# A change to a kernel

A Trainium2 kernel in raw Bass. Each change is traced through the code before it is run; then its result is given, and at the end why.

## The inputs

From the reference program:

~~~python
kernel_name = 'mk_conv_preact_d4_conv_nchw64_2818c5'
~~~

The reference program's inputs, by name, type and shape:

~~~text
x: float32 [8, 64, 96, 96]
L0_conv_W_qkv: float32 [384, 64]
L0_conv_W_out: float32 [64, 128]
L0_conv_b_out: float32 [64]
L0_conv_gamma: float32 [64]
L0_conv_beta: float32 [64]
L1_conv_W_off: float32 [128, 64, 3, 3]
L1_conv_W_conv: float32 [64, 64, 3, 3]
L1_conv_b_conv: float32 [64]
L2_conv_weight: float32 [64, 64, 3, 3]
L2_conv_bias: float32 [64]
L3_conv_weight: float32 [64, 64, 3, 3]
L3_conv_bias: float32 [64]
L3_conv_cm_weight: float32 [27, 72, 3, 3]
L3_conv_cm_bias: float32 [27]
~~~

## The kernel

This version passes the check below. Parts that the changes do not touch are left out, as marked.

~~~python
from contextlib import ExitStack
import concourse.bass as bass
from concourse import mybir
ALU = mybir.AluOpType
ACT = mybir.ActivationFunctionType
AX = mybir.AxisListType
F32 = mybir.dt.float32
I32 = mybir.dt.int32
C = 64
HW = 96
TOK = HW * HW
PAD1 = HW + 2
PAD2 = HW + 4
CHUNK = 1024
NCHUNK = TOK // CHUNK
TILES = TOK // 128
ROWS = 4
RT = HW // ROWS
RN = ROWS * HW
KK = 9
R = 2
DROWS = 8
DN = DROWS * HW
GROUPS = TILES // 2
STEPS = 4
GN = 256
NG = 2
META = 4 * (KK + 4 * KK)
TAB_W = HW + 3
TAB_H = HW + 2
TAB = TAB_H * TAB_W
DIRECTIONS = ((0, 1), (1, -1), (1, 0), (1, 1))
PLANE = 20 * 512
CUT = 80
PIECES = PAD2 * PAD2 // CUT
CREDIT = 8
EPS = 1e-5
G_NORM = NCHUNK
G_TAPS = (G_NORM + 1, G_NORM + 1 + 12)
G_CONV = (G_TAPS[1] + 6, G_TAPS[1] + 10)
assert G_CONV[1] + 4 == GROUPS
PLACES = {0: ((), (), (), (), (), ()),
          1: (((0, 0),), (), ((0, 1),), ((0, 2),), ((0, 3),), ((0, None),)),
          2: (((0, 0), (0, 1)), ((0, 2),), ((0, 3),), ((0, None), (1, 0), (1, 1)), ((1, 2), (1, 3)), ((1, None),))}
CONV_PLACES = ((0,), (1,), (2,), (3,), (), (None,))
FAR_BITS = 0x40000000
assert R == 2
class Chain:
    def __init__(self, engine, sem):
        self.engine, self.sem, self.count, self.before = engine, sem, 0, None
    def after(self):
        if self.before is not None:
            self.engine.wait_ge(*self.before)
            self.before = None
        return self.engine
    def own(self, instruction):
        instruction.then_inc(self.sem, 1)
        self.count += 1
        self.before = (self.sem, self.count)
        return self.before
    def named(self, instruction, sem, value):
        instruction.then_inc(sem, 1)
        self.before = (sem, value)
        return self.before
    def at(self, earlier):
        self.engine.wait_ge(*earlier)
        return self.engine
    def restart(self):
        if self.before is not None:
            self.after()
            self.engine.sem_inc(self.sem, 1)
        if self.count:
            self.engine.sem_clear(self.sem)
        self.count = 0
def build(nc, x, Wqkv, Wout, b_out, gamma, beta, Woff, Wconv, b_conv, W2, b2, W3, b3, Wcm, bcm, out):
    NB = x.shape[0]
    NP = NB // 2
    xin = x.rearrange("b c h w -> (b c) (h w)")
    xout = out.rearrange("b c h w -> (b c) (h w)")
    with ExitStack() as ctx:
        def sb(name, shape, dt=F32):
            return ctx.enter_context(nc.sbuf_tensor(name, shape, dt))
        def dram(name, shape):
            return nc.dram_tensor(name, shape, F32, kind="Internal").ap()
        def sem(name):
            s = ctx.enter_context(nc.semaphore(name))
            sems.append(s)
            return s
# ... lines 89 to 95 left out
        R1 = sb("region1", [128, PAD2 * PAD2])
        R2 = sb("region2", [128, PAD1 * PAD1])
        T = sb("work", [128, 13 * DN])
        ident = sb("ident", [128, 128])
# ... lines 100 to 107 left out
        wout = sb("wout", [128, C])
        woff = sb("woff", [128, 2, KK, 128])
        wconv = sb("wconv", [128, KK, 128])
        w2 = sb("w2", [128, KK, 128])
        wcm = sb("wcm", [128, KK, 54])
        wcs = sb("wcs", [128, 3, 54])
        w3 = sb("w3", [128, 5, C])
        chan = sb("chan", [128, 6])
        bcm_sb = sb("bcm_sb", [64, 1])
        neg_y = sb("neg_y", [128, HW])
# ... lines 118 to 135 left out
        G = sb("gathered_corners", [128, NG, KK, 4 * C])
        V = sb("sampled", [128, 2, KK * C])
        VT = sb("sampled_by_channel", [128, 2, 5, GN])
        res = sb("res", [128, GN])
        ob = sb("ob", [128, GN])
        ps = ctx.enter_context(nc.psum_tensor("ps", [128, 8, 512], F32))
# ... lines 142 to 147 left out
        m_mm, m_cp, t1_mm, t1_cp, at_mm, at_cp, y_mm, y_cp = map(sem, (
            "m_mm", "m_cp", "t1_mm", "t1_cp", "at_mm", "at_cp", "y_mm", "y_cp"))
        y_scaled, x1_ready, x1_stored, xn1_ready = map(sem, ("y_scaled", "x1_ready", "x1_stored", "xn1_ready"))
        off_mm, off_read, hats_x, hats_y, hat_used, u_max, max_tr, deformed = map(sem, (
            "off_mm", "off_read", "hats_x", "hats_y", "hat_used", "u_max", "max_tr", "deformed"))
        x1_back, conv_mm, conv_added = map(sem, ("x1_back", "conv_mm", "conv_added"))
        xn2_ready, c2_mm, c2_added = map(sem, ("xn2_ready", "c2_mm", "c2_added"))
        x3_stored, xn3_ready = sem("x3_stored"), sem("xn3_ready")
        n_copied, n_squared, n_tr, tab_cp, borders, cst_zeroed = map(sem, (
            "n_copied", "n_squared", "n_tr", "tab_cp", "borders", "cst_zeroed"))
# ... lines 158 to 168 left out
        weighted, transposed, vt_copied, proj_done, group_added, res_loaded, out_stored = map(sem, (
            "weighted", "transposed", "vt_copied", "proj_done", "group_added", "res_loaded", "out_stored"))
# ... lines 171 to 173 left out
        pad1_2 = R2[:, :].rearrange("p (h w) -> p h w", w=PAD1)
# ... lines 175 to 178 left out
        u_, v_ = T[:, 0:DN], T[:, DN:2 * DN]
# ... lines 180 to 182 left out
        omT = T[:, 0:TILES * 54].rearrange("p (t j) -> p t j", j=54)
        cst = [T[:, 3888 + i * 576:3888 + (i + 1) * 576].rearrange("p (h w) -> p h w", w=HW) for i in range(2)]
        omt = [T[0:54, 5040 + i * RN:5040 + (i + 1) * RN] for i in range(2)]
        nst = [T[:, i * RN:(i + 1) * RN] for i in range(2)]
        pr = [T[:, (2 + 5 * i) * RN:(7 + 5 * i) * RN].rearrange("p (k n) -> p k n", k=5) for i in range(2)]
        cs = [T[0:10, (12 + i) * RN:(13 + i) * RN] for i in range(2)]
        dots = T[0:PIECES, 6000:6000 + 8 * CUT]
        norm2 = T[0:PIECES, 6000 + 8 * CUT:6000 + 18 * CUT]
        def rows(v):
            return v.rearrange("p (h w) -> p h w", w=HW)
        def setup():
# ... lines 194 to 198 left out
            s_qkv = R1[:, 4800:4800 + 3 * 128].rearrange("p (j i c) -> p j i c", j=3, i=2)
            s_out = R1[0:C, 5200:5328]
            w2sum = R1[0:C, 5400:5409]
            w2rep = R1[0:C, 5412:5412 + KK * 64].rearrange("p (k m) -> p k m", k=KK)
            s_w3t = R1[0:C, 6000:6576].rearrange("p (k c) -> p k c", k=KK)
            s_cmt = R1[0:27, 6600:6600 + KK * 2 * C].rearrange("p (k i c) -> p k i c", k=KK, i=2)
            s_offt = R2[:, 0:1152].rearrange("p (k i c) -> p k i c", k=KK, i=2)
# ... lines 206 to 233 left out
            with nc.Block() as block:
                @block.sync
                def _(sp):
                    for dst, src in loads:
                        sp.dma_start(dst, src).then_inc(setup_dma, 16)
                    sp.wait_ge(setup_v, 1)
                    for dst, src in stores:
                        sp.dma_start(dst, src).then_inc(setup_a, 16)
                    sp.wait_ge(setup_a, 16 * len(stores))
# ... lines 243 to 245 left out
                    def band(m, size, value, width=128):
                        chain.own(chain.after().memset(m, value))
                        v = m.rearrange("p (g d) -> p g d", d=size)
                        chain.own(chain.after().affine_select(out=v, in_=v, pattern=[[-size, width // size], [0, size]],
                                                              compare_op=ALU.is_ge, fill=0.0, base=0, channel_multiplier=1))
                        chain.own(chain.after().affine_select(out=v, in_=v, pattern=[[size, width // size], [0, size]],
                                                              compare_op=ALU.is_ge, fill=0.0, base=size - 1, channel_multiplier=-1))
# ... lines 253 to 268 left out
                POOL_OPS = 15 + 6
# ... lines 270 to 292 left out
                def _(v):
# ... lines 294 to 302 left out
                    for a in range(2 * R + 1):
                        chain.own(chain.after().memset(taps[:, a:a + 1], float(R - a)))
                    chain.own(chain.after().memset(taps[:, 2 * R + 1:2 * R + 2], 1.0))
                    chain.own(chain.after().memset(w2[:].rearrange("p a b -> p (a b)"), 0.0))
                    chain.own(chain.after().memset(sel[:].rearrange("p a b -> p (a b)"), 0.0))
                    for i in range(2):
                        for k in range(4):
                            chain.own(chain.after().memset(sel[64 * i:64 * i + 64, k, 4 * i + k:4 * i + k + 1], 1.0))
                        chain.own(chain.after().memset(sel[64 * i:64 * i + 64, 4, 8 + i:9 + i], 1.0))
                    v.wait_ge(setup_pool, POOL_OPS)
# ... lines 313 to 326 left out
                    chain.own(chain.after().tensor_copy(s_w3t, s_w3.rearrange("p (c k) -> p k c", k=KK)))
                    chain.own(chain.after().tensor_copy(wv[:, :], s_qkv[:, 2, 0, :]))
                    chain.own(chain.after().tensor_reduce(w2sum, s_w2.rearrange("p (c k) -> p k c", k=KK), AX.X, ALU.add))
                    chain.own(chain.after().tensor_copy(w2rep, w2sum.unsqueeze(2).to_broadcast([C, KK, 64])))
                    chain.after()
                    v.nop().then_inc(setup_v, 1)
                    for q, (src, cols, copies) in enumerate(steps):
# ... lines 334 to 338 left out
                    q = len(steps)
                    v.wait_ge(setup_pe, q + 1)
                    chain.own(chain.after().memset(wcs[:, :, :], 0.0))
                    for k in range(KK):
                        for i in range(2):
                            chain.own(chain.after().tensor_copy(w2[64 * i:64 * i + 64, k, 64 * i:64 * i + 64],
                                                                ps[64 * i:64 * i + 64, k // 8, 64 * (k % 8):64 * (k % 8) + 64]))
                    chain.after()
                    v.nop().then_inc(setup_v, 1)
                @block.tensor
                def _(pe):
                    pe.wait_ge(setup_pool, POOL_OPS)
                    pe.wait_ge(setup_v, 2)
                    for q, (src, cols, copies) in enumerate(steps):
                        if q >= 8:
                            pe.wait_ge(setup_v, 2 + q - 7)
                        m = src.shape[1]
                        pe.matmul(ps[0:m, q % 8, 0:cols], src, ident[0:cols, 0:cols], start=True, stop=True).then_inc(setup_pe, 1)
                    pe.wait_ge(setup_v, 2 + len(steps))
                    for k in range(KK):
                        for i in range(2):
                            mm = pe.matmul(ps[64 * i:64 * i + 64, k // 8, 64 * (k % 8):64 * (k % 8) + 64], w2rep[:, k, :],
                                           ident[0:C, 0:C], start=True, stop=True, tile_position=(0, 64 * i))
                    mm.then_inc(setup_pe, 1)
            cm = Wcm
            pieces = []
# ... lines 365 to 375 left out
                def _(sp):
                    with nc.allow_non_contiguous_dma(reason="a few hundred words, once"):
                        for dst, src in pieces:
                            sp.dma_start(dst, src).then_inc(res_loaded, 16)
                    sp.wait_ge(res_loaded, 16 * len(pieces))
            with nc.Block() as block:
                @block.sync
                def _(sp):
                    for s in sems:
                        sp.sem_clear(s)
        def program(block, p, prepare, sample):
# ... lines 387 to 404 left out
            def conv_rhs(view, border, r, dy, dx, count=ROWS):
                return view[:, bass.ds(r + (border + dy), count), border + dx:border + dx + HW]
# ... lines 407 to 409 left out
                    def load_meta(g, slot):
                        sp.dma_start(metas[:, slot, :], meta_before[:, bass.ds(g * META, META)]).then_inc(meta_loaded[slot], 16)
                    def group(g, e, last):
                        sp.dma_start(res[:, :], x3_before[:, bass.ds(g * GN, GN)]).then_inc(res_loaded, 16)
                        if not last:
                            sp.wait_ge(weighted, g * STEPS + CREDIT)
                            load_meta(g + 1, 1 - e)
                        sp.wait_ge(group_added, g + 2)
                        sp.dma_start(out_before[:, bass.ds(g * GN, GN)], ob[:, :]).then_inc(out_stored, 16)
# ... lines 419 to 490 left out
            def _(v):
                ch = Chain(v, dve_own)
                def group_norm(q, tiles, eps, affine=False):
                    ch.own(ch.after().bn_aggr(mv, bst[:, 0:tiles, :].rearrange("p t s -> p (t s)")))
                    ch.own(ch.after().tensor_tensor(tmp1, mv[:, 0:1], mv[:, 0:1], ALU.mult))
                    ch.own(ch.after().tensor_tensor(st2[:, 1:2], mv[:, 1:2], tmp1, ALU.add))
                    ch.named(ch.after().tensor_copy(st2[:, 0:1], mv[:, 0:1]), gn_in, q + 1)
                    v.wait_ge(gn_avg, q + 1)
                    ch.own(ch.after().tensor_copy(gm, ps[:, 0, 0:2]))
                    ch.own(ch.after().tensor_tensor(tmp1, gm[:, 0:1], gm[:, 0:1], ALU.mult))
                    ch.own(ch.after().tensor_tensor(tmp1, gm[:, 1:2], tmp1, ALU.subtract))
                    ch.named(ch.after().tensor_scalar(var, tmp1, 0.0, eps, ALU.max, ALU.add), gn_var, q + 1)
                    v.wait_ge(gn_sd, q + 1)
                    ch.own(ch.after().reciprocal(scale, sd))
                    if affine:
                        ch.own(ch.after().tensor_tensor(scale, scale, c_gamma, ALU.mult))
                    ch.own(ch.after().scalar_tensor_tensor(out=shift, in0=gm[:, 0:1], scalar=-1.0, in1=scale, op0=ALU.mult, op1=ALU.mult))
                    if affine:
                        ch.own(ch.after().tensor_tensor(shift, shift, c_beta, ALU.add))
                    ch.after()
                    v.nop().then_inc(gn_ready, 1)
                def zero_border(view, border, side):
                    ch.own(ch.after().memset(view[:, 0:border, :], 0.0))
                    ch.own(ch.after().memset(view[:, side - border:side, :], 0.0))
                    ch.own(ch.after().memset(view[:, border:side - border, 0:border], 0.0))
                    ch.own(ch.after().memset(view[:, border:side - border, side - border:side], 0.0))
                def weigh(g, slot, s):
                    b = s % NG
                    v.wait_ge(gathered[b], g * (KK * 16 * STEPS // NG) + KK * 16 * (s // NG + 1))
                    Gs = G[:, b].rearrange("p k (q c) -> p (k q) c", c=C)
                    w = metas[:, slot, STEPS * KK + s * 4 * KK:STEPS * KK + (s + 1) * 4 * KK] if isinstance(slot, int) else \
                        metas[:].rearrange("p e m -> p (e m)")[:, bass.ds(slot * META + (STEPS * KK + s * 4 * KK), 4 * KK)]
                    ch.own(ch.after().tensor_tensor(Gs, Gs, w.unsqueeze(2).to_broadcast([128, 4 * KK, C]), ALU.mult))
                    G2 = G[:, b]
                    ch.own(ch.after().tensor_tensor(G2[:, :, 0:2 * C], G2[:, :, 0:2 * C], G2[:, :, 2 * C:4 * C], ALU.add))
                    v.wait_ge(transposed, g * STEPS + (s + 1))
                    ch.named(ch.after().tensor_tensor(V[:, s % 2].rearrange("p (k c) -> p k c", c=C), G2[:, :, 0:C], G2[:, :, C:2 * C], ALU.add),
                              weighted, g * STEPS + (s + 1 + CREDIT))
                def finish(g):
                    v.wait_ge(proj_done, g * 2 + 4)
                    v.wait_ge(res_loaded, g * 16 + 16)
                    v.wait_ge(out_stored, g * 16 + 16)
                    ch.named(ch.after().scalar_tensor_tensor(out=ob[:, :], in0=ps[:, 7, 0:GN], scalar=c_b3, in1=res[:, :], op0=ALU.add, op1=ALU.add),
                              group_added, g + 2)
                def steps_of(g, slot, steps):
                    if sample:
                        for s in steps:
                            if s is None:
                                finish(g)
                            else:
                                weigh(g, slot, s)
                for s_, count in ((y_cp, 1), (off_read, 1), (hat_used, 2), (conv_added, 2), (c2_added, 2),
                                  (n_tr, 2), (tab_put[0], 32), (tab_put[1], 32), (cos_mm, 2),
                                  (cos_cp, 2), (cos_put[0], 16), (cos_put[1], 16), (om_mm, 2), (om_cp, 2), (om_tr, 2),
                                  (om_tcp, 2), (weighted, CREDIT), (transposed, 2), (vt_copied, 1), (proj_done, 2),
# ... lines 546 to 559 left out
                def stage(c):
                    ch.named(ch.after().tensor_scalar(xs, R1[:, bass.ds(c * CHUNK, CHUNK)], scale, shift, ALU.mult, ALU.add),
                              staged, c + 1)
                def chunk(c, last):
# ... lines 564 to 577 left out
                        ch.own(ch.after().tensor_reduce(ksum[:, i], ek4[:, i], AX.X, ALU.add))
                        ch.own(ch.after().reciprocal(kmax[:, i], ksum[:, i]))
                        ch.named(ch.after().tensor_tensor(ek4[:, i], ek4[:, i], wide(kmax[:, i]), ALU.mult), k_norm, c * 2 + (i + 1))
                    steps_of(c, slot, (2, 3))
                    v.wait_ge(q_exp, c * 2 + 2)
                    ch.own(ch.after().reciprocal(sumq[:, 2:4], sumq[:, 0:2]))
                    v.wait_ge(m_mm, c * 2 + 2)
# ... lines 585 to 595 left out
                            ch.own(ins)
                        else:
                            ch.named(ins, at_cp, c + 1)
                    if not last:
                        v.wait_ge(y_mm, c + 1)
                        stage(c + 1)
                    v.wait_ge(y_cp, c + 2)
                    for i in range(2):
                        ch.own(ch.after().bn_stats(small[:, 16 + 6 * i:22 + 6 * i], R2[:, bass.ds(c * CHUNK + 512 * i, 512)]))
# ... lines 605 to 631 left out
                for e in range(2):
                    with v.Fori(0, 6) as j:
                        t = j + 6 * e
                        y0 = j * DROWS + 48 * e
                        def place(at):
                            for gi, s in PLACES[tiles_groups[e]][at]:
                                if e == 0:
                                    steps_of(j * 2 + (G_TAPS[0] + gi), (G_TAPS[0] + gi) % 2, (s,))
                                else:
                                    steps_of(j + G_TAPS[1], (j + G_TAPS[1]) % 2, (s,))
                        off = ps[:, 0:4, 0:RN].rearrange("p b (n d) -> p b n d", d=2)
                        ny_b = neg_y[:, bass.ds(y0, DROWS)].unsqueeze(2).to_broadcast([128, DROWS, HW])
                        u3, v3 = rows(u_), rows(v_)
                        v.wait_ge(off_mm, t + 1)
                        four = lambda a: a.rearrange("p (b n) -> p b n", b=4)
                        ch.own(ch.after().tensor_copy(four(u_), off[:, :, :, 0]))
                        ch.named(ch.after().tensor_copy(four(v_), off[:, :, :, 1]), off_read, t + 2)
                        ch.own(ch.after().tensor_tensor(u3, u3, ny_b, ALU.max))
                        ch.own(ch.after().tensor_tensor(v3, v3, nx_b, ALU.max))
                        ch.own(ch.after().scalar_tensor_tensor(out=u3, in0=ny_b, scalar=float(HW - 1), in1=u3, op0=ALU.add, op1=ALU.min))
                        ch.own(ch.after().scalar_tensor_tensor(out=v3, in0=nx_b, scalar=float(HW - 1), in1=v3, op0=ALU.add, op1=ALU.min))
                        ch.named(ch.after().tensor_reduce(mx, T[:, 0:2 * DN], AX.X, ALU.max, apply_absolute_value=True), u_max, t + 1)
# ... lines 654 to 657 left out
                        def product(ia, ib, to, earlier):
                            src = pad2_1[:, bass.ds(y0 + (2 + ia - R), DROWS), 2 + ib - R:2 + ib - R + HW]
                            if ia == 0:
                                v.wait_ge(hats_x, t * 5 + (ib + 1))
                            return ch.own(ch.at(earlier).tensor_tensor(rows(to), rows(hx[:, ib]), src, ALU.mult))
                        def add(to, other, earlier):
                            return ch.own(ch.at(earlier).tensor_tensor(to, to, other, ALU.add))
# ... lines 665 to 715 left out
                        ch.before = None
                        v.sem_clear(dve_own)
                        ch.count = 0
                v.wait_ge(x1_back, 16)
                with v.Fori(0, 4) as j:
                    for e in range(6):
                        t = j * 6 + e
                        steps_of(j + G_CONV[0], (j + G_CONV[0]) % 2, CONV_PLACES[e])
                        v.wait_ge(conv_mm, t + 1)
                        xt = R1[:, bass.ds(t * RN, RN)]
                        ch.own(ch.after().scalar_tensor_tensor(out=xt, in0=ps[:, e % 2, 0:RN], scalar=c_conv, in1=xt, op0=ALU.add, op1=ALU.add))
# ... lines 727 to 729 left out
                    ch.restart()
                group_norm(3, RT, EPS)
                ch.restart()
                with v.Fori(0, 4) as j:
                    for e in range(6):
                        t = j * 6 + e
                        steps_of(j + G_CONV[1], (j + G_CONV[1]) % 2, CONV_PLACES[e])
                        v.wait_ge(c2_mm, t + 1)
                        xt = R1[:, bass.ds(t * RN, RN)]
                        ch.own(ch.after().scalar_tensor_tensor(out=xt, in0=ps[:, e % 2, 0:RN], scalar=c_b2, in1=xt, op0=ALU.add, op1=ALU.add))
# ... lines 740 to 772 left out
                M = TILES * KK
# ... lines 774 to 778 left out
                def each(f):
                    for i in range(2):
                        f(i)
# ... lines 782 to 815 left out
            def _(act):
                ch = Chain(act, act_own)
                def affine(out, in_):
                    return nc.scalar.activation(out, in_, ACT.Identity, bias=shift, scale=scale)
                def root(q):
                    act.wait_ge(gn_var, q + 1)
                    nc.scalar.activation(sd, var, ACT.Sqrt).then_inc(gn_sd, 1)
                def turned(g, s):
                    t2, i = s // 2, s % 2
                    if t2 == 0:
                        act.wait_ge(proj_done, g * 2 + (i + 1))
                    act.wait_ge(transposed, g * STEPS + (s + 3))
                    nc.scalar.copy(VT[:, i, 0:4, 128 * t2:128 * t2 + 128], ps[:, 5, :].rearrange("p (k n) -> p k n", k=4))
                    nc.scalar.copy(VT[0:64, i, 4, 128 * t2:128 * t2 + 128], ps[0:64, 6, 0:128]).then_inc(vt_copied, 1)
                def steps_of(g, steps):
                    if sample:
                        for s in steps:
                            if s is not None:
                                turned(g, s)
# ... lines 835 to 841 left out
                with act.Fori(0, NCHUNK) as c:
# ... lines 843 to 853 left out
                    for i in range(2):
                        act.wait_ge(q_tr, c * 2 + (i + 1))
                        nc.scalar.copy(half(eqT, i), bank2(i)).then_inc(q_cp, 1)
                    steps_of(c, (2, 3))
                    act.wait_ge(y_mm, c + 1)
                    nc.scalar.activation(R2[:, bass.ds(c * CHUNK, CHUNK)], bank2(1), ACT.Identity, bias=c_out).then_inc(y_cp, 1)
                root(1)
                act.wait_ge(gn_ready, 2)
                for c in range(NCHUNK):
                    w = slice(c * CHUNK, c * CHUNK + CHUNK)
# ... lines 864 to 867 left out
                act.wait_ge(gn_ready, 3)
                affine(pad2_1[:, 2:2 + HW, 2:2 + HW], rows(x_flat2)).then_inc(xn1_ready, 1)
                steps_of(G_NORM, range(STEPS))
                for e in range(2):
                    with act.Fori(0, 6) as j:
                        t = j + 6 * e
                        def place(at):
                            for gi, s in PLACES[tiles_groups[e]][at]:
                                steps_of(j * 2 + (G_TAPS[0] + gi) if e == 0 else j + G_TAPS[1], (s,))
# ... lines 877 to 898 left out
                root(3)
                act.wait_ge(gn_ready, 4)
                affine(pad1_2[:, 1:1 + HW, 1:1 + HW], rows(x_flat1)).then_inc(xn2_ready, 1)
                with act.Fori(0, 4) as j:
                    steps_of(j + G_CONV[1], range(STEPS))
                root(4)
                act.wait_ge(gn_ready, 5)
                act.dma_start(x3p, x_flat1).then_inc(x3_stored, 16)
                affine(pad1_2[:, 1:1 + HW, 1:1 + HW], rows(x_flat1)).then_inc(xn3_ready, 1)
                act.wait_ge(xn3_ready, 1)
                ch.after()
                ch.own(nc.scalar.copy(carry[:, :, :], zero[0:HW, 0:2 * C].rearrange("p (i c) -> p i c", i=2)))
                ch.restart()
                def feed(t, e):
                    here = pad1_2[:, bass.ds(t * ROWS + 1, ROWS), 1:1 + HW]
                    act.wait_ge(n_tr, t + 1)
                    act.wait_ge(cos_mm, t + 1)
                    nc.scalar.copy(rows(nst[e]), here).then_inc(n_copied, 1)
                    nc.scalar.activation(rows(pr[e][:, 4]), here, ACT.Square).then_inc(n_squared, 1)
                def tabulate(t, e, puts):
# ... lines 919 to 957 left out
            def _(pe):
                def group_mean(q, matrix):
                    pe.wait_ge(gn_in, q + 1)
                    pe.matmul(ps[:, 0, 0:2], matrix, st2[:, :], start=True, stop=True).then_inc(gn_avg, 1)
                def project(i):
                    for k in range(5):
                        mm = pe.matmul(ps[64 * i:64 * i + 64, 7, 0:GN], w3[:, k, :], VT[:, i, k, :], start=k == 0, stop=k == 4,
                                       tile_position=(0, 64 * i))
                    mm.then_inc(proj_done, 1)
                def turn(g, s):
                    pe.wait_ge(weighted, g * STEPS + (s + 1 + CREDIT))
                    pe.wait_ge(vt_copied, g * STEPS + (s + 1))
                    for k in range(4):
                        pe.transpose(ps[:, 5, 128 * k:128 * k + 128], V[:, s % 2, 128 * k:128 * k + 128], ident[:, :])
                    pe.transpose(ps[0:64, 6, 0:128], V[:, s % 2, 512:576], ident[:, :]).then_inc(transposed, 1)
                    if s >= STEPS - 2:
                        pe.wait_ge(vt_copied, g * STEPS + (s + 2))
                        if s == STEPS - 2:
                            pe.wait_ge(group_added, g + 1)
                        project(s % 2)
                def steps_of(g, steps):
                    if sample:
                        for s in steps:
                            if s is not None:
                                turn(g, s)
# ... lines 983 to 987 left out
                with pe.Fori(0, NCHUNK) as c:
                    pe.wait_ge(staged, c + 1)
                    for i in range(2):
                        if i == 1:
                            pe.wait_ge(y_cp, c + 1)
                        for t in range(8):
                            q = i * 8 + t
                            mm = pe.matmul(ps[:, q // 4, 128 * (q % 4):128 * (q % 4) + 128], xs[:, 128 * t:128 * t + 128],
                                           wk[:, i, :], start=True, stop=True)
                        mm.then_inc(k_mm, 1)
                    steps_of(c, (0,))
                    for i in range(2):
                        pe.wait_ge(k_sub, c * 2 + (i + 1))
                        for h in range(2):
                            mm = pe.matmul(ps[:, 2 * i + h, :], wq[:, i, :], xs[:, 512 * h:512 * h + 512], start=True, stop=True)
                        mm.then_inc(q_mm, 1)
                    steps_of(c, (1,))
                    for i in range(2):
                        pe.wait_ge(q_exp, c * 2 + (i + 1))
                        for q in range(8 * i, 8 * i + 8):
                            mm = pe.transpose(ps[:, q // 4, 128 * (q % 4):128 * (q % 4) + 128], eq[:, 128 * q:128 * q + 128], ident[:, :])
                        mm.then_inc(q_tr, 1)
                    steps_of(c, (2,))
                    for i in range(2):
                        pe.wait_ge(q_cp, c * 2 + (i + 1))
                        pe.wait_ge(k_norm, c * 2 + (i + 1))
                        for t in range(8):
                            q = slice(128 * (8 * i + t), 128 * (8 * i + t) + 128)
                            mm = pe.matmul(ps[:, 4, 128 * i:128 * i + 128], eqT[:, q], ek[:, q], start=t == 0, stop=t == 7)
                        mm.then_inc(m_mm, 1)
                    steps_of(c, (3,))
                    pe.wait_ge(m_cp, c * 2 + 2)
                    for i in range(2):
                        mm = pe.matmul(ps[:, 4, 256 + 64 * i:320 + 64 * i], m_bd[:, i, :], wout[:, :], start=True, stop=True)
                    mm.then_inc(t1_mm, 1)
                    pe.wait_ge(t1_cp, c + 1)
                    for i in range(2):
                        mm = pe.matmul(ps[64 * i:64 * i + 64, 4, 384:448], wv[:, :], t1_sb[:, i, :], start=True, stop=True,
                                       tile_position=(0, 64 * i))
                    mm.then_inc(at_mm, 1)
                    pe.wait_ge(at_cp, c + 1)
                    for h in range(2):
                        mm = pe.matmul(ps[:, 2 + h, :], at_bd[:, :], xs[:, 512 * h:512 * h + 512], start=True, stop=True)
                    mm.then_inc(y_mm, 1)
                group_mean(1, oct_avg[:, :])
                group_mean(2, pair_avg[:, :])
                steps_of(G_NORM, range(STEPS))
                pe.wait_ge(borders, 1)
                pe.wait_ge(xn1_ready, 1)
                def offset_bank(e, j, b):
                    for k in range(KK):
                        mm = pe.matmul(ps[:, b, 0:RN], woff[:, e, k, :], conv_rhs(pad2_1, 2, j * 16 + 4 * b, k // 3 - 1, k % 3 - 1),
                                       start=k == 0, stop=k == KK - 1)
                    if b == 3:
                        mm.then_inc(off_mm, 1)
                def offset_tile(e, j, following):
                    t = j + 6 * e
                    pe.wait_ge(u_max, t + 1)
                    pe.matmul(ps[0:1, 4, 0:128], mx, ident[:, :], start=True, stop=True).then_inc(max_tr, 1)
                    for at in range(6):
                        for gi, s in PLACES[tiles_groups[e]][at]:
                            steps_of(j * 2 + (G_TAPS[0] + gi) if e == 0 else j + G_TAPS[1], (s,))
                        if at < 4 and following is not None:
                            if at == 0:
                                pe.wait_ge(off_read, t + 2)
                            offset_bank(*following, at)
                for b in range(4):
# ... lines 1055 to 1058 left out
                    offset_tile(e, 5, (1, 0) if e == 0 else None)
                pe.wait_ge(deformed, 12)
                pe.wait_ge(borders, 2)
                def conv(added, done, weights, flip, g0):
                    with pe.Fori(0, 4) as j:
                        for e in range(6):
                            pe.wait_ge(added, j * 6 + (e + 1))
                            for k in range(KK):
                                dy, dx = flip * (k // 3 - 1), flip * (k % 3 - 1)
                                mm = pe.matmul(ps[:, e % 2, 0:RN], weights[:, k, :], conv_rhs(pad1_2, 1, (j * 6 + e) * ROWS, dy, dx),
                                               start=k == 0, stop=k == KK - 1)
                            mm.then_inc(done, 1)
                            steps_of(j + g0, CONV_PLACES[e])
                conv(conv_added, conv_mm, wconv, 1, G_CONV[0])
                group_mean(3, pair_avg[:, :])
                pe.wait_ge(xn2_ready, 1)
                conv(c2_added, c2_mm, w2, -1, G_CONV[1])
                group_mean(4, pair_avg[:, :])
                with pe.Fori(0, RT // 2) as j:
                    for e in range(2):
# ... lines 1079 to 1083 left out
                        for k in range(5):
                            mm = pe.matmul(ps[0:10, e, 0:RN], sel[:, k, :], pr[e][:, k, :], start=k == 0, stop=k == 4)
                        mm.then_inc(cos_mm, 1)
                        for r in range(ROWS):
                            mm = pe.transpose(ps[0:HW, 2 + e, 128 * r:128 * r + 128], nst[e][:, HW * r:HW * r + HW], ident[:, :])
# ... lines 1089 to 1108 left out
        def stage(p, prepare, sample):
            with nc.Block() as block:
                program(block, p, prepare, sample)
            with nc.Block() as block:
                @block.sync
                def _(sp):
                    for s in sems:
                        if s not in gathered:
                            sp.sem_clear(s)
                @block.gpsimd
                def _(pool):
                    if sample:
                        for s in gathered:
                            pool.wait_ge(s, KK * 16 * STEPS // NG * GROUPS)
                        pool.dma_reset(range(gathered[0].num, gathered[-1].num + 1))
                        for s in gathered:
                            pool.sem_clear(s)
# ... lines 1126 to 1130 left out
_INS = ["x", "L0_conv_W_qkv", "L0_conv_W_out", "L0_conv_b_out", "L0_conv_gamma", "L0_conv_beta", "L1_conv_W_off",
        "L1_conv_W_conv", "L1_conv_b_conv", "L2_conv_weight", "L2_conv_bias", "L3_conv_weight", "L3_conv_bias",
        "L3_conv_cm_weight", "L3_conv_cm_bias"]
def kernel(**inputs):
# ... lines 1135 to 1140 left out
    for name in _INS:
        a = _np.ascontiguousarray(inputs[name])
        arrays[f"in_{name}_dram"] = a
        args.append(nc.dram_tensor(f"in_{name}_dram", a.shape, _mybir.dt.from_np(a.dtype), kind="ExternalInput").ap())
    out = nc.dram_tensor("out_0_dram", inputs["x"].shape, _mybir.dt.float32, kind="ExternalOutput").ap()
# ... lines 1146 to 1149 left out
~~~

## The check

Each version is built for the chip and then run in the instruction-level simulator with its race detector on. The run must end, and the outputs must be finite and agree with the reference within bounds. A version can fail by a data race, a semaphore race, a deadlock, NaN or inf, wrong values, a read of memory that it has not written, or a refusal by the build. The simulator fills memory that was never written with NaN and refuses most reads of bytes that still belong to an earlier tile. The race detector takes semaphore waits and drains, with what follows from them, as order. Queue order serves between TensorE's matmuls and transposes, except in the row-tile case below; on another engine it does not order a compute instruction's write after an earlier compute instruction's read, whatever the distance. It also counts as data races, when nothing orders them, two engines on one PSUM bank and 32-partition quadrant, reads included; two matmuls from different row tiles of one tiling mode into one bank and quadrant; and two Pool instructions in which different Q7 cores both read or both write the same 16 partitions, the cores being counted from each operand's start partition. A wait on an engine's compute instruction covers its earlier compute instructions. Most reads of SBUF or PSUM bytes last written under another tensor's name are refused, padding included.

## Change 1, to the kernel above

~~~diff
--- before.py
+++ after.py
@@ -43,6 +43,7 @@
           1: (((0, 0),), (), ((0, 1),), ((0, 2),), ((0, 3),), ((0, None),)),
           2: (((0, 0), (0, 1)), ((0, 2),), ((0, 3),), ((0, None), (1, 0), (1, 1)), ((1, 2), (1, 3)), ((1, None),))}
 CONV_PLACES = ((0,), (1,), (2,), (3,), (), (None,))
+SUM_PLACES = ((0,), (), (), (1,), (), (), (2,), (), (3,), (), (), (None,))
 FAR_BITS = 0x40000000
 assert R == 2
 class Chain:
@@ -108,7 +109,8 @@
         wout = sb("wout", [128, C])
         woff = sb("woff", [128, 2, KK, 128])
         wconv = sb("wconv", [128, KK, 128])
-        w2 = sb("w2", [128, KK, 128])
+        w2 = sb("w2", [6, 3, 128])
+        sum_to = sb("sum_to", [128, 3, 6])
         wcm = sb("wcm", [128, KK, 54])
         wcs = sb("wcs", [128, 3, 54])
         w3 = sb("w3", [128, 5, C])
@@ -151,7 +153,7 @@
         off_mm, off_read, hats_x, hats_y, hat_used, u_max, max_tr, deformed = map(sem, (
             "off_mm", "off_read", "hats_x", "hats_y", "hat_used", "u_max", "max_tr", "deformed"))
         x1_back, conv_mm, conv_added = map(sem, ("x1_back", "conv_mm", "conv_added"))
-        xn2_ready, c2_mm, c2_added = map(sem, ("xn2_ready", "c2_mm", "c2_added"))
+        xn2_ready, c2_sum, c2_copied, c2_mm, c2_added = map(sem, ("xn2_ready", "c2_sum", "c2_copied", "c2_mm", "c2_added"))
         x3_stored, xn3_ready = sem("x3_stored"), sem("xn3_ready")
         n_copied, n_squared, n_tr, tab_cp, borders, cst_zeroed = map(sem, (
             "n_copied", "n_squared", "n_tr", "tab_cp", "borders", "cst_zeroed"))
@@ -183,6 +185,7 @@
         omT = T[:, 0:TILES * 54].rearrange("p (t j) -> p t j", j=54)
         cst = [T[:, 3888 + i * 576:3888 + (i + 1) * 576].rearrange("p (h w) -> p h w", w=HW) for i in range(2)]
         omt = [T[0:54, 5040 + i * RN:5040 + (i + 1) * RN] for i in range(2)]
+        sums = T[0:6, 0:PAD1 * HW].rearrange("p (h w) -> p h w", w=HW)
         nst = [T[:, i * RN:(i + 1) * RN] for i in range(2)]
         pr = [T[:, (2 + 5 * i) * RN:(7 + 5 * i) * RN].rearrange("p (k n) -> p k n", k=5) for i in range(2)]
         cs = [T[0:10, (12 + i) * RN:(13 + i) * RN] for i in range(2)]
@@ -199,7 +202,7 @@
             s_qkv = R1[:, 4800:4800 + 3 * 128].rearrange("p (j i c) -> p j i c", j=3, i=2)
             s_out = R1[0:C, 5200:5328]
             w2sum = R1[0:C, 5400:5409]
-            w2rep = R1[0:C, 5412:5412 + KK * 64].rearrange("p (k m) -> p k m", k=KK)
+            w2rep = R1[0:C, 5412:5412 + 36].rearrange("p (r i m) -> p r i m", r=3, i=2)
             s_w3t = R1[0:C, 6000:6576].rearrange("p (k c) -> p k c", k=KK)
             s_cmt = R1[0:27, 6600:6600 + KK * 2 * C].rearrange("p (k i c) -> p k i c", k=KK, i=2)
             s_offt = R2[:, 0:1152].rearrange("p (k i c) -> p k i c", k=KK, i=2)
@@ -303,9 +306,12 @@
                     for a in range(2 * R + 1):
                         chain.own(chain.after().memset(taps[:, a:a + 1], float(R - a)))
                     chain.own(chain.after().memset(taps[:, 2 * R + 1:2 * R + 2], 1.0))
-                    chain.own(chain.after().memset(w2[:].rearrange("p a b -> p (a b)"), 0.0))
+                    chain.own(chain.after().memset(sum_to[:].rearrange("p a b -> p (a b)"), 0.0))
+                    chain.own(chain.after().memset(w2rep[:, :, :, :], 0.0))
                     chain.own(chain.after().memset(sel[:].rearrange("p a b -> p (a b)"), 0.0))
                     for i in range(2):
+                        for q in range(3):
+                            chain.own(chain.after().memset(sum_to[64 * i:64 * i + 64, q, 2 * q + i:2 * q + i + 1], 1.0))
                         for k in range(4):
                             chain.own(chain.after().memset(sel[64 * i:64 * i + 64, k, 4 * i + k:4 * i + k + 1], 1.0))
                         chain.own(chain.after().memset(sel[64 * i:64 * i + 64, 4, 8 + i:9 + i], 1.0))
@@ -327,7 +333,8 @@
                     chain.own(chain.after().tensor_copy(s_w3t, s_w3.rearrange("p (c k) -> p k c", k=KK)))
                     chain.own(chain.after().tensor_copy(wv[:, :], s_qkv[:, 2, 0, :]))
                     chain.own(chain.after().tensor_reduce(w2sum, s_w2.rearrange("p (c k) -> p k c", k=KK), AX.X, ALU.add))
-                    chain.own(chain.after().tensor_copy(w2rep, w2sum.unsqueeze(2).to_broadcast([C, KK, 64])))
+                    for i in range(2):
+                        chain.own(chain.after().tensor_copy(w2rep[:, :, i, i:6:2], w2sum.rearrange("p (r q) -> p r q", r=3)))
                     chain.after()
                     v.nop().then_inc(setup_v, 1)
                     for q, (src, cols, copies) in enumerate(steps):
@@ -339,10 +346,7 @@
                     q = len(steps)
                     v.wait_ge(setup_pe, q + 1)
                     chain.own(chain.after().memset(wcs[:, :, :], 0.0))
-                    for k in range(KK):
-                        for i in range(2):
-                            chain.own(chain.after().tensor_copy(w2[64 * i:64 * i + 64, k, 64 * i:64 * i + 64],
-                                                                ps[64 * i:64 * i + 64, k // 8, 64 * (k % 8):64 * (k % 8) + 64]))
+                    chain.own(chain.after().tensor_copy(w2[:].rearrange("p r m -> p (r m)"), ps[0:6, 0, 0:RN]))
                     chain.after()
                     v.nop().then_inc(setup_v, 1)
                 @block.tensor
@@ -355,10 +359,8 @@
                         m = src.shape[1]
                         pe.matmul(ps[0:m, q % 8, 0:cols], src, ident[0:cols, 0:cols], start=True, stop=True).then_inc(setup_pe, 1)
                     pe.wait_ge(setup_v, 2 + len(steps))
-                    for k in range(KK):
-                        for i in range(2):
-                            mm = pe.matmul(ps[64 * i:64 * i + 64, k // 8, 64 * (k % 8):64 * (k % 8) + 64], w2rep[:, k, :],
-                                           ident[0:C, 0:C], start=True, stop=True, tile_position=(0, 64 * i))
+                    for q in range(6):
+                        mm = pe.matmul(ps[0:6, 0, 64 * q:64 * q + 64], w2rep[:, q // 2, q % 2, :], ident[0:C, 0:C], start=True, stop=True)
                     mm.then_inc(setup_pe, 1)
             cm = Wcm
             pieces = []
@@ -539,7 +541,7 @@
                                 finish(g)
                             else:
                                 weigh(g, slot, s)
-                for s_, count in ((y_cp, 1), (off_read, 1), (hat_used, 2), (conv_added, 2), (c2_added, 2),
+                for s_, count in ((y_cp, 1), (off_read, 1), (hat_used, 2), (conv_added, 2), (c2_copied, 2), (c2_added, 2),
                                   (n_tr, 2), (tab_put[0], 32), (tab_put[1], 32), (cos_mm, 2),
                                   (cos_cp, 2), (cos_put[0], 16), (cos_put[1], 16), (om_mm, 2), (om_cp, 2), (om_tr, 2),
                                   (om_tcp, 2), (weighted, CREDIT), (transposed, 2), (vt_copied, 1), (proj_done, 2),
@@ -578,7 +580,7 @@
                         ch.own(ch.after().tensor_reduce(ksum[:, i], ek4[:, i], AX.X, ALU.add))
                         ch.own(ch.after().reciprocal(kmax[:, i], ksum[:, i]))
                         ch.named(ch.after().tensor_tensor(ek4[:, i], ek4[:, i], wide(kmax[:, i]), ALU.mult), k_norm, c * 2 + (i + 1))
-                    steps_of(c, slot, (2, 3))
+                    steps_of(c, slot, (2,))
                     v.wait_ge(q_exp, c * 2 + 2)
                     ch.own(ch.after().reciprocal(sumq[:, 2:4], sumq[:, 0:2]))
                     v.wait_ge(m_mm, c * 2 + 2)
@@ -596,6 +598,7 @@
                             ch.own(ins)
                         else:
                             ch.named(ins, at_cp, c + 1)
+                    steps_of(c, slot, (3,))
                     if not last:
                         v.wait_ge(y_mm, c + 1)
                         stage(c + 1)
@@ -643,11 +646,12 @@
                         ny_b = neg_y[:, bass.ds(y0, DROWS)].unsqueeze(2).to_broadcast([128, DROWS, HW])
                         u3, v3 = rows(u_), rows(v_)
                         v.wait_ge(off_mm, t + 1)
-                        four = lambda a: a.rearrange("p (b n) -> p b n", b=4)
-                        ch.own(ch.after().tensor_copy(four(u_), off[:, :, :, 0]))
-                        ch.named(ch.after().tensor_copy(four(v_), off[:, :, :, 1]), off_read, t + 2)
-                        ch.own(ch.after().tensor_tensor(u3, u3, ny_b, ALU.max))
-                        ch.own(ch.after().tensor_tensor(v3, v3, nx_b, ALU.max))
+                        two_rows = lambda a: a.rearrange("p (b r w) -> p b r w", b=4, r=2)
+                        off4 = off.rearrange("p b (r w) d -> p b r w d", r=2)
+                        ny4 = neg_y[:, bass.ds(y0, DROWS)].rearrange("p (b r) -> p b r", r=2).unsqueeze(3).to_broadcast([128, 4, 2, HW])
+                        nx4 = neg_y[:, :].unsqueeze(1).unsqueeze(1).to_broadcast([128, 4, 2, HW])
+                        ch.own(ch.after().tensor_tensor(two_rows(u_), off4[:, :, :, :, 0], ny4, ALU.max))
+                        ch.named(v.tensor_tensor(two_rows(v_), off4[:, :, :, :, 1], nx4, ALU.max), off_read, t + 2)
                         ch.own(ch.after().scalar_tensor_tensor(out=u3, in0=ny_b, scalar=float(HW - 1), in1=u3, op0=ALU.add, op1=ALU.min))
                         ch.own(ch.after().scalar_tensor_tensor(out=v3, in0=nx_b, scalar=float(HW - 1), in1=v3, op0=ALU.add, op1=ALU.min))
                         ch.named(ch.after().tensor_reduce(mx, T[:, 0:2 * DN], AX.X, ALU.max, apply_absolute_value=True), u_max, t + 1)
@@ -716,6 +720,9 @@
                         ch.before = None
                         v.sem_clear(dve_own)
                         ch.count = 0
+                ch.own(v.memset(sums[:, 0, :], 0.0))
+                ch.own(v.memset(sums[:, PAD1 - 1, :], 0.0))
+                ch.restart()
                 v.wait_ge(x1_back, 16)
                 with v.Fori(0, 4) as j:
                     for e in range(6):
@@ -730,10 +737,14 @@
                     ch.restart()
                 group_norm(3, RT, EPS)
                 ch.restart()
-                with v.Fori(0, 4) as j:
-                    for e in range(6):
-                        t = j * 6 + e
-                        steps_of(j + G_CONV[1], (j + G_CONV[1]) % 2, CONV_PLACES[e])
+                with v.Fori(0, 2) as j:
+                    for e in range(12):
+                        steps_of(j + G_CONV[1], (j + G_CONV[1]) % 2, SUM_PLACES[e])
+                    ch.restart()
+                with v.Fori(0, 2) as j:
+                    for e in range(12):
+                        t = j * 12 + e
+                        steps_of(j + (G_CONV[1] + 2), (j + G_CONV[1]) % 2, SUM_PLACES[e])
                         v.wait_ge(c2_mm, t + 1)
                         xt = R1[:, bass.ds(t * RN, RN)]
                         ch.own(ch.after().scalar_tensor_tensor(out=xt, in0=ps[:, e % 2, 0:RN], scalar=c_b2, in1=xt, op0=ALU.add, op1=ALU.add))
@@ -854,9 +865,10 @@
                     for i in range(2):
                         act.wait_ge(q_tr, c * 2 + (i + 1))
                         nc.scalar.copy(half(eqT, i), bank2(i)).then_inc(q_cp, 1)
-                    steps_of(c, (2, 3))
+                    steps_of(c, (2,))
                     act.wait_ge(y_mm, c + 1)
                     nc.scalar.activation(R2[:, bass.ds(c * CHUNK, CHUNK)], bank2(1), ACT.Identity, bias=c_out).then_inc(y_cp, 1)
+                    steps_of(c, (3,))
                 root(1)
                 act.wait_ge(gn_ready, 2)
                 for c in range(NCHUNK):
@@ -899,8 +911,14 @@
                 root(3)
                 act.wait_ge(gn_ready, 4)
                 affine(pad1_2[:, 1:1 + HW, 1:1 + HW], rows(x_flat1)).then_inc(xn2_ready, 1)
-                with act.Fori(0, 4) as j:
-                    steps_of(j + G_CONV[1], range(STEPS))
+                with act.Fori(0, 2) as j:
+                    for e in range(12):
+                        t = j * 12 + e
+                        act.wait_ge(c2_sum, t + 1)
+                        nc.scalar.copy(sums[:, bass.ds(t * ROWS + 1, ROWS), :], rows(ps[0:6, e % 2, 0:RN])).then_inc(c2_copied, 1)
+                        steps_of(j + G_CONV[1], SUM_PLACES[e])
+                with act.Fori(0, 2) as j:
+                    steps_of(j + (G_CONV[1] + 2), range(STEPS))
                 root(4)
                 act.wait_ge(gn_ready, 5)
                 act.dma_start(x3p, x_flat1).then_inc(x3_stored, 16)
@@ -970,11 +988,11 @@
                     for k in range(4):
                         pe.transpose(ps[:, 5, 128 * k:128 * k + 128], V[:, s % 2, 128 * k:128 * k + 128], ident[:, :])
                     pe.transpose(ps[0:64, 6, 0:128], V[:, s % 2, 512:576], ident[:, :]).then_inc(transposed, 1)
-                    if s >= STEPS - 2:
-                        pe.wait_ge(vt_copied, g * STEPS + (s + 2))
-                        if s == STEPS - 2:
-                            pe.wait_ge(group_added, g + 1)
-                        project(s % 2)
+                    if s == STEPS - 1:
+                        pe.wait_ge(group_added, g + 1)
+                        for i in range(2):
+                            pe.wait_ge(vt_copied, g * STEPS + (s + 1 + i))
+                            project(i)
                 def steps_of(g, steps):
                     if sample:
                         for s in steps:
@@ -1007,7 +1025,6 @@
                         for q in range(8 * i, 8 * i + 8):
                             mm = pe.transpose(ps[:, q // 4, 128 * (q % 4):128 * (q % 4) + 128], eq[:, 128 * q:128 * q + 128], ident[:, :])
                         mm.then_inc(q_tr, 1)
-                    steps_of(c, (2,))
                     for i in range(2):
                         pe.wait_ge(q_cp, c * 2 + (i + 1))
                         pe.wait_ge(k_norm, c * 2 + (i + 1))
@@ -1015,7 +1032,7 @@
                             q = slice(128 * (8 * i + t), 128 * (8 * i + t) + 128)
                             mm = pe.matmul(ps[:, 4, 128 * i:128 * i + 128], eqT[:, q], ek[:, q], start=t == 0, stop=t == 7)
                         mm.then_inc(m_mm, 1)
-                    steps_of(c, (3,))
+                    steps_of(c, (2,))
                     pe.wait_ge(m_cp, c * 2 + 2)
                     for i in range(2):
                         mm = pe.matmul(ps[:, 4, 256 + 64 * i:320 + 64 * i], m_bd[:, i, :], wout[:, :], start=True, stop=True)
@@ -1029,6 +1046,7 @@
                     for h in range(2):
                         mm = pe.matmul(ps[:, 2 + h, :], at_bd[:, :], xs[:, 512 * h:512 * h + 512], start=True, stop=True)
                     mm.then_inc(y_mm, 1)
+                    steps_of(c, (3,))
                 group_mean(1, oct_avg[:, :])
                 group_mean(2, pair_avg[:, :])
                 steps_of(G_NORM, range(STEPS))
@@ -1059,20 +1077,38 @@
                     offset_tile(e, 5, (1, 0) if e == 0 else None)
                 pe.wait_ge(deformed, 12)
                 pe.wait_ge(borders, 2)
-                def conv(added, done, weights, flip, g0):
+                def conv(added, done, weights, g0):
                     with pe.Fori(0, 4) as j:
                         for e in range(6):
                             pe.wait_ge(added, j * 6 + (e + 1))
                             for k in range(KK):
-                                dy, dx = flip * (k // 3 - 1), flip * (k % 3 - 1)
-                                mm = pe.matmul(ps[:, e % 2, 0:RN], weights[:, k, :], conv_rhs(pad1_2, 1, (j * 6 + e) * ROWS, dy, dx),
+                                mm = pe.matmul(ps[:, e % 2, 0:RN], weights[:, k, :],
+                                               conv_rhs(pad1_2, 1, (j * 6 + e) * ROWS, k // 3 - 1, k % 3 - 1),
                                                start=k == 0, stop=k == KK - 1)
                             mm.then_inc(done, 1)
                             steps_of(j + g0, CONV_PLACES[e])
-                conv(conv_added, conv_mm, wconv, 1, G_CONV[0])
+                conv(conv_added, conv_mm, wconv, G_CONV[0])
                 group_mean(3, pair_avg[:, :])
                 pe.wait_ge(xn2_ready, 1)
-                conv(c2_added, c2_mm, w2, -1, G_CONV[1])
+                with pe.Fori(0, 2) as j:
+                    for e in range(12):
+                        t = j * 12 + e
+                        pe.wait_ge(c2_copied, t + 1)
+                        for q in range(3):
+                            mm = pe.matmul(ps[0:6, e % 2, 0:RN], sum_to[:, q, :], conv_rhs(pad1_2, 1, t * ROWS, 0, 1 - q),
+                                           start=q == 0, stop=q == 2)
+                        mm.then_inc(c2_sum, 1)
+                        steps_of(j + G_CONV[1], SUM_PLACES[e])
+                pe.wait_ge(c2_copied, RT + 2)
+                with pe.Fori(0, 2) as j:
+                    for e in range(12):
+                        t = j * 12 + e
+                        pe.wait_ge(c2_added, t + 1)
+                        for r in range(3):
+                            mm = pe.matmul(ps[:, e % 2, 0:RN], w2[:, r, :], sums[:, bass.ds(t * ROWS + (2 - r), ROWS), :],
+                                           start=r == 0, stop=r == 2)
+                        mm.then_inc(c2_mm, 1)
+                        steps_of(j + (G_CONV[1] + 2), SUM_PLACES[e])
                 group_mean(4, pair_avg[:, :])
                 with pe.Fori(0, RT // 2) as j:
                     for e in range(2):
~~~

### Trace

1. Hunks in order.
 - `SUM_PLACES` is added: 12 places holding steps 0 to 3 and one None.
 - `w2` shrinks to [6,3,128] and `sum_to` [128,3,6] is new. Semaphores `c2_sum` and `c2_copied` are new.
 - `sums` = T[0:6, 0:9408] viewed as [6,98,96].
 - Setup: `w2rep` becomes R1[0:64, 5412:5448]. New memsets, two strided copies, six matmuls into bank 0, one copy to `w2`.
 - DVE initial credits gain `(c2_copied, 2)`.
 - Chunk: step 3 moves later on DVE, ACT and PE; step 2 moves later on PE.
 - Offset clamp: two PSUM copies and two max ops become two max ops reading PSUM.
 - DVE memsets rows 0 and 97 of `sums`. The second convolution becomes two loops on PE, ACT and DVE.
 - `turn`: both projections move to step 3.

2. Weight algebra. Old weight: `w2[64i+m, k, 64i+c]` = w2sum[c,k], independent of the input channel m, with shifts flipped. So y_i[c](h,w) is the sum over k of w2sum[c,k] times S_i(h-dy, w-dx), where S_i sums 64 channels. New: `w2rep[:, :, i, i:6:2]` puts w2sum[c,3r+q] at m=2q+i. Matmul index 2r+i writes columns 64(2r+i)..+63, so `w2[2q+i, r, 64i+c]` = w2sum[c,3r+q]. The other parity is zero from the memset. 6*64 = 384 = RN = 3*128, so the copy shapes agree.

3. Shifts. `sum_to[64i.., q, 2q+i]` = 1, so row 2q+i of the sum is S_i at w+(1-q), which is w-dx for dx=q-1. The second stage reads rows `t * ROWS + (2 - r)`. Image row h is stored at h+1, so the row is h+1-r = h-dy. For t=0, r=2 the read starts at row 0 (zeroed); for t=23, r=0 it covers 94..97, the last zeroed. Values match the old sum.

4. Setup order. Is every byte of `w2` written before its read? The copy covers all [6,384], and `setup_pe, q + 1` precedes it. The matmuls follow `setup_v, 2 + len(steps)`, after all step copies have left bank 0. `w2rep` memset, copies and nop are chained. R1 columns 5412..5447 lay inside the old `w2rep`. The memset now runs before `setup_pool`, while loads may be in flight; the load destinations are only partly printed, and the printed ones (4800..5184, 5200..5328, 6000 on) do not meet it. K=64 at row 0 is one row tile for all six matmuls.

5. `turn`. `vt_copied` starts at 1; after (g,s) it is 4g+s+2. At s=3, `vt_copied, g * STEPS + (s + 1 + i)` is 4g+4 for project(0), which needs s=0 and s=2 (4g+4 after s=2). It is 4g+5 for project(1), which needs s=1 and s=3. For g=0 these are 4 and 5. ACT's next write of VT half i waits `proj_done, g * 2 + (i + 1)`; with two credits, group g-1 reaches 2g+1 and 2g+2. Bank 7 is still guarded by `group_added, g + 1`, before both projections. Banks 5 and 6 keep the `g * STEPS + (s + 1)` wait.

6. Does the chunk deadlock? PE: m_mm, turn 2, t1, at, y_mm, turn 3. Turn 2 needs DVE weigh 2 (after `k_norm`, before `q_exp`) and ACT's copy of step 1. ACT: `q_cp`, turned 2, wait `y_mm`, `y_cp`, turned 3. PE reaches y_mm without waiting for turned 2. DVE: weigh 3 after `at_cp`, which needs transposed 4c+4, given by turn 1. PE turn 3 needs that weigh, vt_copied 4c+4 (turned 2), then 4c+5 (turned 3, after y_mm). All precede. Chunk's unprinted lines hold the finish; with `y_cp, c + 2` following step 3 on DVE, a finish beyond it closes, but its line is not printed.

7. Offset clamp. `off4` is [128,4,2,96] with steps 512,192,2; 2*96=192 elements per bank, so the split is exact. `ny4` gives row 2b+r, `nx4` the column, matching `ny_b` and `nx_b`. Three free dims: the vector page names the tensor-tensor layout as three 3-D patterns, so this fits if partitions are counted apart, as the 4-D per-partition layouts suggest. One PSUM input only.
 The second op is issued as `v.tensor_tensor` with no wait: it writes v_, disjoint from u_. The next op waits `off_read` t+2, and a wait on an engine's compute instruction covers its earlier compute instructions, so u_ is ready too. PE's refill after `off_read, t + 2` is ordered behind both reads.

8. `sums` memory. 9408 columns fit within 9984. The two memsets hit T columns 0..95 and 9312..9407 straight after the offset loop, with `ch.before = None`. Can an earlier access to those bytes be open? u_ gets rewritten at the next tile's start from the same empty chain, so its readers must be settled there. Columns 9312.. lie in the thirteenth DN block, whose users are in unprinted lines; the existing `v.sem_clear(dve_own)` suggests a preceding wait on the tile's work, but it is not printed. PE's later read is ordered by `gn_in` for norm 3, since `ch.restart()` waits for both memsets.
 ACT's row writes follow `gn_ready, 4`, behind DVE's use of T.

9. First loop. `c2_copied` starts at 2: t=0 and t=1 pass, t=2 needs 3, given by copy 0, the reader of the same bank. Middle t=12 needs 13, given by copy 10; t=23 needs 24, given by copy 21, bank 1. Then `RT + 2` = 26 = 2+24. Every row 1..96 is written before the second loop.
 The places agree on PE, ACT and DVE: at e=8 PE sums, then waits for turned 3, and ACT has `c2_sum` 9 already. No cycle.

10. Second loop. `c2_added` starts at 2, and t waits t+1, so the bank was read by add t-2. `c2_mm` t+1 reaches 24 as DVE expects. ACT runs turned steps only. Groups are G_CONV[1]+2 and +3; slot `(j + G_CONV[1]) % 2` keeps parity under +2. The K=6 matmuls all sit at row tile 0, and group_mean(4) comes after DVE has drained both banks.

11. Later uses of T. ACT's `feed` writes nst after `gn_ready, 5`, which follows the last `c2_mm`. `cst` (3888..5039) overlaps `pr` and `cs`, so zeroing it must come after the cosine phase, not during `sums`.

12. A stage with no sampling leaves DVE's first loop empty. The old ACT `Fori(0, 4)` over `steps_of` was also empty in that case, and it built; `restart` with count 0 and no pending wait emits nothing. The new semaphores go through `sem`, so they are in `sems` and are cleared.

13. Weighing: algebra, counts and bank hand-offs close. The riskiest new access is the memset of `sums` into T, closed on the reader side by `ch.restart()` before `gn_in`; on the earlier side it leans on unprinted waits of the offset loop. No failure follows from the printed lines, so the forecast is a pass, with a data race at that memset as the main residual.

Verdict before the run: it passes the check (chance of passing: 77 in 100).

### Result

The version passed the check.

## Why change 1 passed

A near version deadlocked:

~~~text
DeadlockException: Deadlock detected!
simulate(): machine quiescent with 7 timeline(s) still parked — deadlock:
  Core 0: DVE waits for an instruction of its own.
  The program has branches, so an instruction said to be still to come may never run.
  Core 0: DVE is stuck at I-13518 (FusedRegOps, just before kernel.py:732): dve_own (Sem105) is 0 and must be >= 2. DVE I-2255 (TensorScalarPtr, kernel.py:732) adds 1 on each pass of its loop, and DVE is stuck in that loop at I-13518; 490 more instructions would add to it.
[cut]
~~~

From that version to this one:

~~~diff
--- before.py
+++ after.py
@@ -723,4 +723,5 @@
                 ch.own(v.memset(sums[:, 0, :], 0.0))
                 ch.own(v.memset(sums[:, PAD1 - 1, :], 0.0))
+                ch.restart()
                 v.wait_ge(x1_back, 16)
                 with v.Fori(0, 4) as j:
~~~

The easiest place to break was the `Chain` count on entry to the first-convolution DVE loop (the one with `conv_mm`). The two new lines `ch.own(v.memset(sums[:, 0, :], 0.0))` and `ch.own(v.memset(sums[:, PAD1 - 1, :], 0.0))` leave `ch.count` at 2 and `ch.before` at `(dve_own, 2)`. The loop `with v.Fori(0, 4) as j:` is traced once: its first `ch.after()` would emit a wait for `dve_own` >= 2 inside the body, and its closing `ch.restart()` clears the semaphore.

In the near version, which lacks only the `ch.restart()` after the memsets, the first trip passes, since the memsets supply 2. The clear at the body's end then leaves 0, and the second trip meets the same wait for 2. The message says so: `dve_own` "is 0 and must be >= 2", in a loop whose own instruction would add to it later.

The added `ch.restart()` waits for the memsets, clears `dve_own` and sets `count` to 0 and `before` to None, so each trip starts from the same state. The rule comes from the code: a loop body that ends by clearing its semaphore must be entered with the chain empty.

The trace in hindsight. The forecast was right, but no step reached the deciding point. Step 8 cites `ch.restart()` only because it "waits for both memsets" before `gn_in`; the line's needed job is to empty the chain before the loop. The `ch.restart()` at the end of that loop's body would wait on the chain before `gn_in` in any case.

Step 1 is false where it says that in `turn` "both projections move to step 3": `project(1)` already ran at step 3, and only `project(0)` moves. Step 4 is loose where it counts the R1 columns from 6000 on among the printed load destinations: `s_w3t` there is written by a `tensor_copy`, and the list of loads is not printed. Neither bears on the result.

The pass settles, for the checker, the doubts left on unprinted lines: the finish in step 6, the earlier users of the thirteenth block in step 8, the load destinations in step 4, and the operand dimensions guessed in step 7.

To carry over. When instructions counted on a chained semaphore are added just before a hardware loop whose body clears that semaphore, check that the count and the pending wait are emptied before the loop, since a wait traced into the body repeats on every trip.
